# A change to a kernel

A Trainium2 kernel in Tile for eight cores. Each change is traced through the code before it is run; then its result is given, and at the end why.

## The inputs

From the reference program:

~~~python
kernel_name = 'mk_vit_tower_d2_tok_img1024_r4_cc9b58'
~~~

The reference program's inputs, by name, type and shape, before any split over the cores:

~~~text
x: bfloat16 [128, 3, 64, 64]
L0_tok_W: bfloat16 [256, 768]
L0_tok_b: bfloat16 [256]
L0_tok_pos_emb: bfloat16 [16, 256]
L0_attn_W_attn: bfloat16 [256, 768]
L0_attn_b_attn: bfloat16 [768]
L0_attn_W_proj: bfloat16 [256, 256]
L0_attn_b_proj: bfloat16 [256]
L0_ffn_gate_w: bfloat16 [8, 256]
L0_ffn_gate_b: bfloat16 [8]
L0_ffn_w0: bfloat16 [8, 512, 256]
L0_ffn_b0: bfloat16 [8, 512]
L0_ffn_w1: bfloat16 [8, 512, 256]
L0_ffn_b1: bfloat16 [8, 512]
L0_ffn_w2: bfloat16 [8, 256, 512]
L0_ffn_b2: bfloat16 [8, 256]
L1_attn_W_qkv: bfloat16 [256, 768]
L1_attn_b_qkv: bfloat16 [768]
L1_attn_W_proj: bfloat16 [256, 256]
L1_attn_b_proj: bfloat16 [256]
L1_ffn_Wr: bfloat16 [256, 9]
L1_ffn_Wg: bfloat16 [9, 256, 704]
L1_ffn_Wu: bfloat16 [9, 256, 704]
L1_ffn_Wd: bfloat16 [9, 704, 256]
~~~

## The kernel

This version passes the check below.

~~~python
import numpy as np
import ml_dtypes
from concourse import mybir
from concourse import bass
from concourse.kernels.custom_comms.mesh import tile_mesh_allgather_device
BF = mybir.dt.bfloat16
F16 = mybir.dt.float16
F32 = mybir.dt.float32
ALU = mybir.AluOpType
ACT = mybir.ActivationFunctionType
AX = mybir.AxisListType
CORES = ("core_a", "core_b", "hbm")
GROUPS = [list(range(8))]
def input_shard_spec():
    return {
        "x": (CORES, None, None, None),
        "L0_ffn_w0": (CORES, None, None),
        "L0_ffn_w1": (CORES, None, None),
        "L0_ffn_w2": (CORES, None, None),
    }
def _consts():
    bf = ml_dtypes.bfloat16
    p = np.arange(128)
    ident = np.eye(128, dtype=np.float32)
    mask = np.repeat((p[:, None] // 16 == np.arange(8)[None, :]).astype(np.float32), 16, axis=1)
    sel = np.zeros((128, 128), np.float32)
    for n in range(16):
        sel[n] = p % 16 == n
    sel[16] = 1.0
    q = p % 16
    k = np.arange(16)
    causal = np.where(k[None, :] > q[:, None], -1e30, 0.0)
    alibi = np.zeros((128, 2, 16), np.float32)
    for m in range(2):
        h = p // 16 + 8 * m
        slope = 2.0 ** -(h + 1.0)
        alibi[:, m] = np.where(k[None, :] > q[:, None], -1e30, 4.0 * slope[:, None] * (k[None, :] - q[:, None]))
    rot = np.zeros((128, 16, 128), np.float32)
    freqs = 10000.0 ** (-2.0 * np.arange(8) / 16)
    for t in range(16):
        for c in range(0, 128, 2):
            a = t * freqs[(c % 16) // 2]
            cs, sn = np.cos(a), np.sin(a)
            rot[c, t, c] = cs
            rot[c + 1, t, c] = -sn
            rot[c, t, c + 1] = sn
            rot[c + 1, t, c + 1] = cs
    packed = np.concatenate([ident, sel, alibi.reshape(128, 32), causal.astype(np.float32)], axis=1).astype(bf)
    return packed, np.concatenate([ident, mask], axis=1).astype(np.float16), rot.reshape(128, 2048).astype(np.float16)
def kernel(tc, ins, outs):
    nc = tc.nc
    out = outs[0]
    packed_np, p16_np, rot_np = _consts()
    packed_d = nc.inline_tensor(packed_np, name="packed_consts")
    p16_d = nc.inline_tensor(p16_np, name="p16_consts")
    rot_d = nc.inline_tensor(rot_np, name="rot_const")
    with tc.block(name="body", schedule_with_timeline_sim=True):
        with tc.sbuf_pool(name="w", bufs=1) as wp, tc.sbuf_pool(name="s", bufs=2) as sp, tc.psum_pool(name="ps", bufs=1) as pp:
            packed = wp.tile([128, 304], BF, name="packed")
            nc.scalar.dma_start(out=packed[:], in_=packed_d[:, :])
            xt = wp.tile([128, 3, 512], BF, name="xt", tag="qbd0")
            nc.sync.dma_start(out=xt[:], in_=ins["x"][:, :, :, :].flatten().rearrange("(j p f) -> p j f", j=3, p=128))
            wtok = wp.tile([128, 2, 768], BF, name="wtok", tag="pbd0")
            nc.scalar.dma_start(out=wtok[:], in_=ins["L0_tok_W"][:, :].rearrange("(a p) f -> p a f", p=128))
            wn_ = wp.tile([128, 3072], BF, name="wn_", tag="w8")
            w0n = wn_[:, 0:1024].rearrange("p (a d) -> p a d", a=4)
            w1n = wn_[:, 1024:2048].rearrange("p (a d) -> p a d", a=4)
            w2n = wn_[:, 2048:3072].rearrange("p (a d) -> p a d", a=2)
            nc.sync.dma_start(out=w1n, in_=ins["L0_ffn_w1"][0].rearrange("(a p) d -> p a d", p=128))
            nc.sync.dma_start(out=w0n, in_=ins["L0_ffn_w0"][0].rearrange("(a p) d -> p a d", p=128))
            nc.sync.dma_start(out=w2n, in_=ins["L0_ffn_w2"][0].rearrange("(a p) h -> p a h", p=128))
            oneh = wp.tile([8, 8, 128], F16, name="oneh")
            neghalf = wp.tile([128, 1], F32, name="neghalf")
            nc.gpsimd.memset(neghalf[:], -0.5)
            warm = wp.tile([128, 1], F32, name="warm")
            nc.scalar.activation(warm[:], neghalf[:], ACT.Exp)
            p16 = wp.tile([128, 256], F16, name="p16")
            nc.sync.dma_start(out=p16[:], in_=p16_d[:, :])
            ident = packed[:, 0:128]
            sel = packed[:, 128:256]
            alibi = packed[:, 256:288].rearrange("p (m k) -> p m k", m=2)
            causal = packed[:, 288:304]
            id16 = p16[:, 0:128]
            mask = p16[:, 128:256].rearrange("p (a b) -> p a b", a=8)
            posb = wp.tile([128, 256], BF, name="posb")
            nc.vector.memset(posb[:], 0.0)
            nc.gpsimd.dma_start(out=posb[0:16], in_=ins["L0_tok_pos_emb"][:, :])
            nc.gpsimd.dma_start(out=posb[16:17], in_=ins["L0_tok_b"][:].rearrange("(a f) -> a f", a=1))
            wqkv = [wp.tile([128, 2, 768], BF, name=f"wqkv{l}") for l in range(2)]
            wproj = [wp.tile([128, 2, 256], BF, name=f"wproj{l}") for l in range(2)]
            nc.sync.dma_start(out=wqkv[0][:], in_=ins["L0_attn_W_attn"][:, :].rearrange("(a p) f -> p a f", p=128))
            nc.sync.dma_start(out=wproj[0][:], in_=ins["L0_attn_W_proj"][:, :].rearrange("(a p) f -> p a f", p=128))
            rowsb = wp.tile([128, 2, 768], BF, name="rowsb")
            nc.vector.memset(rowsb[:], 0.0)
            ones1 = wp.tile([128, 128], BF, name="ones1")
            nc.vector.memset(ones1[:], 0.0)
            nc.vector.memset(ones1[0:1], 1.0)
            gb = wp.tile([128, 8], BF, name="gb")
            nc.vector.memset(gb[:], 0.0)
            bpr = wp.tile([1, 2, 256], BF, name="bpr")
            brows = wp.tile([66, 128], BF, name="brows")
            brv = [brows[64:66], wp.tile([2, 128], BF, name="brow1")[:]]
            gw = wp.tile([8, 256], BF, name="gw")
            b2 = wp.tile([128, 256], BF, name="b2")
            nc.gpsimd.memset(b2[:], 0.0)
            cwTs = [wp.tile([128, 128], F16, name=f"cwT{g}") for g in range(2)]
            for g in range(2):
                nc.gpsimd.memset(cwTs[g][:], 0.0)
            def small_loads(l, q):
                nm, pj = (("L0_attn_b_attn", "L0_attn_b_proj"), ("L1_attn_b_qkv", "L1_attn_b_proj"))[l]
                q.dma_start(out=rowsb[0:1, l, 0:512], in_=ins[nm][0:512].rearrange("(a f) -> a f", a=1))
                q.dma_start(out=brv[l], in_=ins[nm][512:768].rearrange("(c p) -> c p", p=128))
                q.dma_start(out=bpr[0:1, l], in_=ins[pj][:].rearrange("(a f) -> a f", a=1))
            small_loads(0, nc.gpsimd)
            nc.gpsimd.dma_start(out=brows[0:32], in_=ins["L0_ffn_b0"][:, :].rearrange("e (c p) -> (e c) p", p=128))
            nc.gpsimd.dma_start(out=brows[32:64], in_=ins["L0_ffn_b1"][:, :].rearrange("e (c p) -> (e c) p", p=128))
            nc.sync.dma_start(out=gw[:], in_=ins["L0_ffn_gate_w"][:, :])
            nc.gpsimd.dma_start(out=gb[0:1], in_=ins["L0_ffn_gate_b"][:].rearrange("(a f) -> a f", a=1))
            nc.sync.dma_start(out=b2[0:8], in_=ins["L0_ffn_b2"][:, :])
            wr = wp.tile([128, 2, 9], BF, name="wr")
            rot = wp.tile([128, 16, 128], F16, name="rot")
            wg = wp.tile([128, 2, 6336], BF, name="wg")
            wu = wp.tile([128, 2, 6336], BF, name="wu")
            wd = wp.tile([128, 50, 256], BF, name="wd")
            wz = wp.tile([128, 4, 256], BF, name="wz")
            nc.vector.memset(wz[0:64], 0.0)
            def load_l1():
                gt = wp.tile([1, 16], BF, name="gt")
                gate = nc.sync.dma_start(out=gt[:], in_=wTa[0:1, 0, 0:16])
                def ld(dst, src):
                    nc.sync.dma_start(out=dst, in_=src)
                with tc.issue_after(gate.ins):
                    ld(wqkv[1][:], ins["L1_attn_W_qkv"][:, :].rearrange("(a p) f -> p a f", p=128))
                    small_loads(1, nc.sync)
                    ld(rot[:], rot_d[:, :].rearrange("p (t f) -> p t f", t=16))
                    ld(wproj[1][:], ins["L1_attn_W_proj"][:, :].rearrange("(a p) f -> p a f", p=128))
                    ld(wr[:], ins["L1_ffn_Wr"][:, :].rearrange("(a p) e -> p a e", p=128))
                    wdf = ins["L1_ffn_Wd"][:, :, :].rearrange("e h d -> (e h) d")
                    for e in range(9):
                        o = 704 * e
                        ld(wg[:, :, o:o + 704], ins["L1_ffn_Wg"][e].rearrange("(a p) f -> p a f", p=128))
                        ld(wu[:, :, o:o + 704], ins["L1_ffn_Wu"][e].rearrange("(a p) f -> p a f", p=128))
                        if e % 2 == 0:
                            c0 = 11 * e // 2
                            n = min(11, 49 - c0)
                            ld(wd[:, c0:c0 + n], wdf[128 * c0:128 * (c0 + n)].rearrange("(a p) d -> p a d", p=128))
                            if e < 8:
                                r = 704 * (e + 1)
                                ld(wz[64:128, e // 2], wdf[r:r + 64])
                            else:
                                ld(wd[0:64, 49], wdf[6272:6336])
            def pbank(shape, dt, tag, bufs):
                return pp.tile(shape, dt, name="p_" + tag, tag=tag, bufs=bufs)
            marks = {}
            def layernorm_T(g, key, bank):
                def S_(shape, dt, name):
                    return sp.tile(shape, dt, name=name, tag=name + key, bufs=1)
                st = S_([128, 6], F32, "st")
                nc.vector.bn_stats(st[:], h[g][:])
                mv = S_([128, 2], F32, "mv")
                nc.vector.bn_aggr(mv[:], st[:])
                rs = S_([128, 1], F32, "rs")
                ve = S_([128, 1], F32, "ve")
                nc.gpsimd.tensor_scalar(ve[:], mv[:, 1:2], 1e-5, None, ALU.add)
                nc.gpsimd.tensor_tensor(rs[:], ve[:], neghalf[:], ALU.pow)
                xn = S_([128, 256], F16, "xn")
                nc.vector.tensor_scalar(xn[:], h[g][:], mv[:, 0:1], rs[:], ALU.subtract, ALU.mult)
                pt = pbank([128, 2, 128], F16, bank, 1)
                for c in range(2):
                    nc.tensor.transpose(pt[:, c], xn[:, 128 * c:128 * c + 128], id16)
                xnT = S_([128, 2, 128], F16, "xnT")
                nc.vector.tensor_copy(xnT[:], pt[:])
                return xnT
            def attention(l, g):
                def S_(shape, dt, name):
                    return sp.tile(shape, dt, name=name, tag=f"{name}a{g}", bufs=1)
                W = wqkv[l]
                xnT = layernorm_T(g, f"a{g}", f"m{g}")
                ps = pbank([128, 4, 128], F32, f"m{g}", 1)
                for j in range(4):
                    biased = l == 1 or j < 2
                    if biased:
                        nc.tensor.matmul(ps[:, j], rowsb[:, l, 128 * j:128 * j + 128], ones1[:], start=True, stop=False)
                    for c in range(2):
                        nc.tensor.matmul(ps[:, j], W[:, c, 128 * j:128 * j + 128], xnT[:, c], start=c == 0 and not biased, stop=c == 1)
                qk = S_([128, 4, 128], F16, "qk")
                nc.vector.tensor_copy(qk[:, 0:2], ps[:, 0:2])
                nc.scalar.copy(qk[:, 2:4], ps[:, 2:4])
                if l == 1:
                    ps = pbank([128, 4, 8, 16], F32, f"m{g}", 1)
                    for t in range(16):
                        nc.tensor.matmul(
                            ps[:, :, :, t], rot[:, t], qk[:].rearrange("p j (i t) -> p j i t", t=16)[:, :, :, t],
                            start=True, stop=True, skip_group_check=True,
                        )
                    qk = S_([128, 4, 128], F16, "qr")
                    nc.vector.tensor_copy(qk[:, 0:2], ps[:, 0:2].rearrange("p j i t -> p j (i t)"))
                    nc.scalar.copy(qk[:, 2:4], ps[:, 2:4].rearrange("p j i t -> p j (i t)"))
                qbd = wp.tile([128, 2, 8, 8, 16], F16, name="qbd", tag=f"qbd{g}")
                for m in range(2):
                    nc.vector.tensor_tensor(
                        qbd[:, m],
                        qk[:, m].rearrange("p (i q) -> p i q", q=16).unsqueeze(2).broadcast_to([128, 8, 8, 16]),
                        mask.unsqueeze(1).broadcast_to([128, 8, 8, 16]), ALU.mult,
                    )
                V = S_([128, 16, 17], F16, "V")
                nc.gpsimd.memset(V[:, :, 16:17], 1.0)
                pv = pbank([128, 16, 16], F32, f"m{g}", 1)
                for c in range(2):
                    nc.tensor.matmul(pv[:].rearrange("p a b -> p (a b)"), xnT[:, c], W[:, c, 512:768], start=c == 0, stop=c == 1)
                nc.scalar.copy(V[:, :, 0:16], pv[:])
                S = pbank([128, 2, 8, 16], F32, f"m{g}", 1)
                bm = alibi.unsqueeze(2).broadcast_to([128, 2, 8, 16]) if l == 0 else causal.unsqueeze(1).broadcast_to([128, 16, 16])
                nc.tensor.matmul(S[:], ident, bm, start=True, stop=False, skip_group_check=True)
                for m in range(2):
                    for i in range(8):
                        marks[f"s{l}{g}"] = nc.tensor.matmul(S[:, m, i], qbd[:, m, i].rearrange("p a b -> p (a b)"), qk[:, 2 + m, 16 * i:16 * i + 16], start=False, stop=True, skip_group_check=True).ins
                Sv = S[:].rearrange("p m i k -> p (m i) k")
                mx = S_([128, 16], F32, "mx")
                nc.vector.tensor_reduce(mx[:], Sv, AX.X, ALU.max)
                sc = S_([128, 16, 16], F32, "sc")
                nc.vector.tensor_tensor(sc[:], Sv, mx[:].unsqueeze(2).broadcast_to([128, 16, 16]), ALU.subtract)
                P = S_([128, 256], F16, "P")
                nc.scalar.activation(P[:], sc[:].rearrange("p a b -> p (a b)"), ACT.Exp, scale=0.25)
                if l == 0 and g == 1:
                    nc.scalar.activation(warm[:], P[:, 0:1], ACT.Silu)
                pt = pbank([128, 2, 128], F16, f"m{g}", 1)
                for m in range(2):
                    nc.tensor.transpose(pt[:, m], P[:, 128 * m:128 * m + 128], id16)
                PT = S_([128, 256], F16, "PT")
                nc.vector.tensor_copy(PT[:], pt[:].rearrange("p a b -> p (a b)"))
                pbd = wp.tile([128, 16, 8, 16], F16, name="pbd", tag=f"pbd{g}")
                for m in range(2):
                    nc.vector.tensor_tensor(
                        pbd[:, 8 * m:8 * m + 8],
                        PT[:, 128 * m:128 * m + 128].rearrange("p (h q) -> p h q", q=16).unsqueeze(2).broadcast_to([128, 8, 8, 16]),
                        mask.unsqueeze(1).broadcast_to([128, 8, 8, 16]), ALU.mult,
                    )
                O = pbank([128, 16, 17], F32, f"m{g}", 1)
                for hh in range(16):
                    nc.tensor.matmul(O[:, hh], pbd[:, hh].rearrange("p a b -> p (a b)"), V[:, hh], start=True, stop=True, skip_group_check=True)
                ri = S_([128, 16], F32, "ri")
                nc.vector.reciprocal(ri[:], O[:, :, 16])
                On = S_([128, 256], F16, "On")
                nc.vector.tensor_tensor(On[:].rearrange("p (a b) -> p a b", b=16), O[:, :, 0:16], ri[:].unsqueeze(2).broadcast_to([128, 16, 16]), ALU.mult)
                pt2 = pbank([128, 2, 128], F16, f"m{g}", 1)
                for c in range(2):
                    nc.tensor.transpose(pt2[:, c], On[:, 128 * c:128 * c + 128], id16)
                oT = S_([128, 2, 128], F16, "oT")
                nc.scalar.copy(oT[:], pt2[:])
                ps = pbank([128, 256], F32, f"m{g}", 1)
                nc.tensor.matmul(ps[:], ones1[:], rowsb[:, l, 512:768], start=True, stop=False)
                for c in range(2):
                    nc.tensor.matmul(ps[:], oT[:, c], wproj[l][:, c], start=False, stop=c == 1)
                nc.vector.tensor_tensor(h[g][:], h[g][:], ps[:], ALU.add)
            def router(lg_ps, E, S_):
                lg = S_([128, E], F32, "lg")
                nc.vector.tensor_copy(lg[:], lg_ps)
                m8 = S_([128, 8], F32, "m8")
                nc.vector.max(m8[:], lg[:])
                df = S_([128, 1], F32, "df")
                nc.vector.tensor_tensor(df[:], m8[:, 0:1], m8[:, 1:2], ALU.subtract)
                th = S_([128, 1], F32, "th")
                nc.scalar.activation(th[:], df[:], ACT.Tanh, scale=0.5)
                wd_ = S_([128, 1], F32, "wd_")
                nc.vector.tensor_scalar(wd_[:], th[:], -0.5, 0.5, ALU.mult, ALU.add)
                t1 = S_([128, E], F32, "t1")
                nc.vector.tensor_scalar(t1[:], lg[:], m8[:, 0:1], th[:], ALU.is_ge, ALU.mult)
                t2 = S_([128, E], F32, "t2")
                nc.vector.tensor_scalar(t2[:], lg[:], m8[:, 1:2], None, ALU.is_ge)
                cw = S_([128, E], F32, "cw")
                nc.vector.scalar_tensor_tensor(cw[:], t1[:], wd_[:], t2[:], ALU.add, ALU.mult)
                return cw
            def ffn0(g):
                def S_(shape, dt, name):
                    return sp.tile(shape, dt, name=name, tag=f"{name}f{g}", bufs=1)
                xnT = layernorm_T(g, f"f{g}", "r")
                ps = pbank([128, 8], F32, "r", 1)
                nc.tensor.matmul(ps[:], ones1[:], gb[:], start=True, stop=False)
                for c in range(2):
                    nc.tensor.matmul(ps[:], xnT[:, c], gwT[:, c], start=False, stop=c == 1)
                cw = router(ps[:], 8, S_)
                cwh = S_([128, 8], F16, "cwh")
                nc.vector.tensor_copy(cwh[:], cw[:])
                pt = pbank([8, 128], F16, "r", 1)
                nc.tensor.transpose(pt[:], cwh[:], id16)
                cwT = cwTs[g]
                nc.vector.tensor_copy(cwT[0:8], pt[:])
                cwB = wp.tile([128, 8, 128], F16, name="cwB", tag=("w8", "wtm")[g])
                for q in range(2):
                    ps = pbank([128, 4, 128], F32, "r", 1)
                    for s in range(4):
                        nc.tensor.matmul(ps[:, s], oneh[:, 4 * q + s], cwT[0:8], start=True, stop=True, skip_group_check=True)
                    nc.scalar.copy(cwB[:, 4 * q:4 * q + 4], ps[:])
                yield
                po = pbank([128, 256], F32, "o", 1)
                nc.tensor.matmul(po[:], cwT[:], b2[:], start=True, stop=False)
                for e in range(8):
                    act = wp.tile([128, 4, 128], F16, name="act", tag="act", bufs=5)
                    p0 = pbank([128, 4, 128], F32, "x", 4)
                    p1 = pbank([128, 4, 128], F32, "x", 4)
                    for j, ps in ((0, p1), (1, p0)):
                        for hc in range(4):
                            for c in range(2):
                                o = 1024 * j + 512 * c + 128 * hc
                                marks[f"f0{g}"] = nc.tensor.matmul(ps[:, hc], wTa[:, e, o:o + 128], xnT[:, c], start=c == 0, stop=c == 1).ins
                    sl = sp.tile([128, 4, 128], F16, name="sl4", bufs=3)
                    for hc in range(4):
                        nc.scalar.activation(sl[:, hc], p1[:, hc], ACT.Silu, bias=biasT[:, 32 + 4 * e + hc:33 + 4 * e + hc])
                    for hc in range(4):
                        nc.vector.scalar_tensor_tensor(act[:, hc], p0[:, hc], biasT[:, 4 * e + hc:4 * e + hc + 1], sl[:, hc], ALU.add, ALU.mult)
                    nc.gpsimd.tensor_tensor(act[:], act[:], cwB[:, e].unsqueeze(1).broadcast_to([128, 4, 128]), ALU.mult)
                    for hc in range(4):
                        nc.tensor.matmul(po[:], act[:, hc], wTb[:, e, 256 * hc:256 * hc + 256], start=False, stop=e == 7 and hc == 3)
                nc.vector.tensor_tensor(h[g][:], h[g][:], po[:], ALU.add)
            def ffn1(g):
                def S_(shape, dt, name):
                    return sp.tile(shape, dt, name=name, tag=f"{name}f{g}", bufs=1)
                xnT = layernorm_T(g, f"f{g}", "r")
                ps = pbank([128, 9], F32, "r", 1)
                for c in range(2):
                    nc.tensor.matmul(ps[:], xnT[:, c], wr[:, c], start=c == 0, stop=c == 1)
                cw = router(ps[:], 9, S_)
                yield
                po = None
                for u in range(13):
                    n = 4 if u < 12 else 2
                    act = wp.tile([128, 4, 128], F16, name="act", tag="act", bufs=5)
                    p0 = pbank([128, 4, 128], F32, "x", 4)
                    p1 = pbank([128, 4, 128], F32, "x", 4)
                    for wt, ps in ((wg, p1), (wu, p0)):
                        for s in range(n):
                            f = 4 * u + s
                            M = min(128, 6336 - 128 * f)
                            for c in range(2):
                                marks[f"f1{g}"] = nc.tensor.matmul(ps[0:M, s], wt[:, c, 128 * f:128 * f + M], xnT[:, c], start=c == 0, stop=c == 1).ins
                    sl = sp.tile([128, 4, 128], F16, name="sl4", bufs=3)
                    for a, b, M in ((0, n, 128),) if u < 12 else ((0, 1, 128), (1, 2, 64)):
                        nc.scalar.activation(sl[0:M, a:b], p1[0:M, a:b], ACT.Silu)
                        nc.vector.tensor_tensor(act[0:M, a:b], p0[0:M, a:b], sl[0:M, a:b], ALU.mult)
                    for s in range(n):
                        f = 4 * u + s
                        r = f % 11
                        e = 2 * (f // 11)
                        if r == 0:
                            po = pbank([128, 256], F32, "o", 1)
                        if r == 5:
                            nc.tensor.matmul(po[:], act[0:64, s], wd[0:64, f], start=False, stop=True)
                            nc.vector.scalar_tensor_tensor(h[g][:], po[:], cw[:, e:e + 1], h[g][:], ALU.mult, ALU.add)
                            if e < 8:
                                po = pbank([128, 256], F32, "o", 1)
                                nc.tensor.matmul(po[:], act[:, s], wz[:, e // 2], start=True, stop=False)
                        else:
                            nc.tensor.matmul(po[:], act[:, s], wd[:, f], start=r == 0, stop=r == 10)
                            if r == 10:
                                nc.vector.scalar_tensor_tensor(h[g][:], po[:], cw[:, e + 1:e + 2], h[g][:], ALU.mult, ALU.add)
            xp = wp.tile([128, 3, 4, 128], BF, name="xp", tag="qbd1")
            for j in range(3):
                nc.vector.tensor_copy(
                    xp[:, j].rearrange("p x (a b) -> p x a b", a=8),
                    xt[:, j].rearrange("p (a x b) -> p x a b", a=8, x=4),
                )
            pTs = wp.tile([128, 3, 2, 256], BF, name="pTs", tag="pbd1")
            wTs = wp.tile([128, 6, 256], BF, name="wTs")
            for nx in range(4):
                tmp = pbank([128, 3, 128], BF, "x", 4)
                for j in range(3):
                    nc.tensor.transpose(tmp[:, j], xp[:, j, nx], ident)
                tv = tmp[:].rearrange("p a b -> p (a b)").rearrange("p (i c y a) -> p c i y a", i=16, c=3, y=4)
                for c in range(3):
                    eng = nc.vector.tensor_copy if c != 1 else nc.scalar.copy
                    eng(pTs[:, c].rearrange("p a (i y x) -> p x i y a", y=4, x=4)[:, nx], tv[:, c])
            for f in range(3):
                tmp = pbank([128, 2, 2, 128], BF, "x", 4)
                for s in range(2):
                    for a in range(2):
                        nc.tensor.transpose(tmp[:, s, a], wtok[:, a, 128 * (2 * f + s):128 * (2 * f + s) + 128], ident)
                eng = nc.vector.tensor_copy if f % 2 else nc.scalar.copy
                eng(wTs[:, 2 * f:2 * f + 2].rearrange("p a b -> p (a b)"), tmp[:].rearrange("p s a b -> p (s a b)"))
            h = [wp.tile([128, 256], F32, name=f"h{g}") for g in range(2)]
            for g in range(2):
                ps = pbank([128, 256], F32, f"m{g}", 1)
                for f in range(6):
                    nc.tensor.matmul(ps[:], pTs[:, f // 2, f % 2, 128 * g:128 * g + 128], wTs[:, f], start=f == 0, stop=False)
                nc.tensor.matmul(ps[:], sel, posb[:], start=False, stop=True)
                nc.vector.tensor_copy(h[g][:], ps[:])
            wTm = wp.tile([128, 2048], BF, name="wTm", tag="wtm")
            wTn = wp.tile([128, 1024], BF, name="wTn")
            for j, wn in enumerate((w1n, w0n)):
                for c in range(2):
                    tmp = pbank([128, 4, 128], BF, "x", 4)
                    for a in range(4):
                        nc.tensor.transpose(tmp[:, a], wn[:, a, 128 * c:128 * c + 128], ident)
                    eng = nc.vector.tensor_copy if c else nc.scalar.copy
                    eng(wTm[:, 1024 * j + 512 * c:1024 * j + 512 * c + 512], tmp[:].rearrange("p a b -> p (a b)"))
            for hh in range(2):
                tmp = pbank([128, 2, 2, 128], BF, "x", 4)
                for s in range(2):
                    for a in range(2):
                        k = 2 * hh + s
                        nc.tensor.transpose(tmp[:, s, a], w2n[:, a, 128 * k:128 * k + 128], ident)
                eng = nc.vector.tensor_copy if hh else nc.scalar.copy
                eng(wTn[:, 512 * hh:512 * hh + 512], tmp[:].rearrange("p s a b -> p (s a b)"))
            wTa = wp.tile([128, 8, 2048], BF, name="wTa")
            wTb = wp.tile([128, 8, 1024], BF, name="wTb")
            with tc.collective(replica_groups=GROUPS, shared_outs=[wTa[:], wTb[:]], sems=2) as cc:
                ia = cc.remote_dma_broadcast_einops(wTa[:], wTm[:], remote_sem=cc.sems[0], repeat="R p f -> S p R f")
                ib = cc.remote_dma_broadcast_einops(wTb[:], wTn[:], remote_sem=cc.sems[1], repeat="R p f -> S p R f")
                cc.wait_inc(cc.sems[0], ia, acquire=[wTa[:]])
                cc.wait_inc(cc.sems[1], ib, acquire=[wTb[:]])
            load_l1()
            biasT = wp.tile([128, 66], F32, name="biasT")
            bvT = wp.tile([128, 4], BF, name="bvT")
            tb = pbank([128, 66], BF, "r", 1)
            tc.keep_in_program_order(nc.tensor.transpose(tb[:], brows[:], ident[0:66, 0:66]))
            nc.vector.tensor_copy(biasT[:], tb[:])
            nc.vector.tensor_copy(bvT[:, 0:2], tb[:, 64:66])
            gwT = wp.tile([128, 2, 8], BF, name="gwT")
            tg = pbank([128, 2, 8], BF, "r", 1)
            for c in range(2):
                nc.tensor.transpose(tg[:, c], gw[:, 128 * c:128 * c + 128], ident[0:8, 0:8])
            nc.vector.tensor_copy(gwT[:], tg[:])
            def out_bias(l):
                if l:
                    tv = pbank([128, 2], BF, "r", 1)
                    nc.tensor.transpose(tv[:], brv[1], ident[0:2, 0:2])
                    nc.vector.tensor_copy(bvT[:, 2:4], tv[:])
                ps = pbank([1, 256], F32, "r", 1)
                for c in range(2):
                    nc.tensor.matmul(ps[:], bvT[:, 2 * l + c:2 * l + c + 1], wproj[l][:, c], start=c == 0, stop=c == 1)
                nc.vector.tensor_tensor(rowsb[0:1, l, 512:768], ps[:], bpr[0:1, l], ALU.add)
            f0 = [ffn0(g) for g in range(2)]
            f1 = [ffn1(g) for g in range(2)]
            out_bias(0)
            attention(0, 0)
            nc.vector.tensor_copy(oneh[:], id16[0:8, 0:8].unsqueeze(2).broadcast_to([8, 8, 128]))
            next(f0[0])
            with tc.issue_after(marks["s00"]):
                attention(0, 1)
            next(f0[1])
            next(f0[0], None)
            out_bias(1)
            attention(1, 0)
            next(f1[0])
            with tc.issue_after(marks["f00"]):
                next(f0[1], None)
            attention(1, 1)
            next(f1[1])
            of = out[:, :, :].rearrange("(r g i) n d -> g (i n) r d", r=8, g=2)
            def emit(g):
                hb = wp.tile([128, 256], BF, name=f"hb{g}")
                nc.vector.tensor_copy(hb[:], h[g][:])
                allh = wp.tile([128, 8, 256], BF, name=f"allh{g}", tag=f"qbd{g}")
                tile_mesh_allgather_device(tc, allh[:], hb[:], "R p f -> S p R f", replica_groups=GROUPS)
                nc.sync.dma_start(out=of[g], in_=allh[:])
            next(f1[0], None)
            emit(0)
            with tc.issue_after(marks["f10"]):
                next(f1[1], None)
            emit(1)
~~~

## The check

Each version is built for the chip and then run in the instruction-level simulator with its race detector on. The run must end, and the outputs must be finite and agree with the reference within bounds. A version can fail by a data race, a semaphore race, a deadlock, NaN or inf, wrong values, a read of memory that it has not written, or a refusal by the build. The simulator fills memory that was never written with NaN and refuses most reads of bytes that still belong to an earlier tile. Tile gives a tile its slot at its first write; tiles of one tag take their slots in the order in which the code first writes them, while other ready work may be reordered; a deadlock over slots is found when the kernel is built.

## Change 1, to the kernel above

~~~diff
--- before.py
+++ after.py
@@ -11,6 +11,7 @@
 AX = mybir.AxisListType
 CORES = ("core_a", "core_b", "hbm")
 GROUPS = [list(range(8))]
+SLOTS = 64
 def input_shard_spec():
     return {
         "x": (CORES, None, None, None),
@@ -46,7 +47,9 @@
             rot[c, t, c + 1] = sn
             rot[c + 1, t, c + 1] = cs
     packed = np.concatenate([ident, sel, alibi.reshape(128, 32), causal.astype(np.float32)], axis=1).astype(bf)
-    return packed, np.concatenate([ident, mask], axis=1).astype(np.float16), rot.reshape(128, 2048).astype(np.float16)
+    tri = (p[:, None] < p[None, :]).astype(np.float32)
+    slots = np.tile(np.arange(SLOTS) - 1000.0, (128, 1))
+    return packed, np.concatenate([ident, mask, tri, slots], axis=1).astype(np.float16), rot.reshape(128, 2048).astype(np.float16)
 def kernel(tc, ins, outs):
     nc = tc.nc
     out = outs[0]
@@ -69,12 +72,11 @@
             nc.sync.dma_start(out=w1n, in_=ins["L0_ffn_w1"][0].rearrange("(a p) d -> p a d", p=128))
             nc.sync.dma_start(out=w0n, in_=ins["L0_ffn_w0"][0].rearrange("(a p) d -> p a d", p=128))
             nc.sync.dma_start(out=w2n, in_=ins["L0_ffn_w2"][0].rearrange("(a p) h -> p a h", p=128))
-            oneh = wp.tile([8, 8, 128], F16, name="oneh")
             neghalf = wp.tile([128, 1], F32, name="neghalf")
             nc.gpsimd.memset(neghalf[:], -0.5)
             warm = wp.tile([128, 1], F32, name="warm")
             nc.scalar.activation(warm[:], neghalf[:], ACT.Exp)
-            p16 = wp.tile([128, 256], F16, name="p16")
+            p16 = wp.tile([128, 384 + SLOTS], F16, name="p16")
             nc.sync.dma_start(out=p16[:], in_=p16_d[:, :])
             ident = packed[:, 0:128]
             sel = packed[:, 128:256]
@@ -82,6 +84,8 @@
             causal = packed[:, 288:304]
             id16 = p16[:, 0:128]
             mask = p16[:, 128:256].rearrange("p (a b) -> p a b", a=8)
+            tri = p16[:, 256:384]
+            slots = p16[:, 384:384 + SLOTS]
             posb = wp.tile([128, 256], BF, name="posb")
             nc.vector.memset(posb[:], 0.0)
             nc.gpsimd.dma_start(out=posb[0:16], in_=ins["L0_tok_pos_emb"][:, :])
@@ -92,6 +96,8 @@
             nc.sync.dma_start(out=wproj[0][:], in_=ins["L0_attn_W_proj"][:, :].rearrange("(a p) f -> p a f", p=128))
             rowsb = wp.tile([128, 2, 768], BF, name="rowsb")
             nc.vector.memset(rowsb[:], 0.0)
+            ones16 = wp.tile([128, 128], F16, name="ones16")
+            nc.vector.memset(ones16[:], 1.0)
             ones1 = wp.tile([128, 128], BF, name="ones1")
             nc.vector.memset(ones1[:], 0.0)
             nc.vector.memset(ones1[0:1], 1.0)
@@ -119,11 +125,11 @@
             nc.sync.dma_start(out=b2[0:8], in_=ins["L0_ffn_b2"][:, :])
             wr = wp.tile([128, 2, 9], BF, name="wr")
             rot = wp.tile([128, 16, 128], F16, name="rot")
-            wg = wp.tile([128, 2, 6336], BF, name="wg")
-            wu = wp.tile([128, 2, 6336], BF, name="wu")
-            wd = wp.tile([128, 50, 256], BF, name="wd")
-            wz = wp.tile([128, 4, 256], BF, name="wz")
-            nc.vector.memset(wz[0:64], 0.0)
+            wg = wp.tile([128, 2, 6400], BF, name="wg")
+            wu = wp.tile([128, 2, 6400], BF, name="wu")
+            wd = wp.tile([128, 9, 6, 256], BF, name="wd")
+            nc.gpsimd.memset(wg[:, :, 6336:6400], 0.0)
+            nc.gpsimd.memset(wu[:, :, 6336:6400], 0.0)
             def load_l1():
                 gt = wp.tile([1, 16], BF, name="gt")
                 gate = nc.sync.dma_start(out=gt[:], in_=wTa[0:1, 0, 0:16])
@@ -135,20 +141,12 @@
                     ld(rot[:], rot_d[:, :].rearrange("p (t f) -> p t f", t=16))
                     ld(wproj[1][:], ins["L1_attn_W_proj"][:, :].rearrange("(a p) f -> p a f", p=128))
                     ld(wr[:], ins["L1_ffn_Wr"][:, :].rearrange("(a p) e -> p a e", p=128))
-                    wdf = ins["L1_ffn_Wd"][:, :, :].rearrange("e h d -> (e h) d")
                     for e in range(9):
                         o = 704 * e
                         ld(wg[:, :, o:o + 704], ins["L1_ffn_Wg"][e].rearrange("(a p) f -> p a f", p=128))
                         ld(wu[:, :, o:o + 704], ins["L1_ffn_Wu"][e].rearrange("(a p) f -> p a f", p=128))
-                        if e % 2 == 0:
-                            c0 = 11 * e // 2
-                            n = min(11, 49 - c0)
-                            ld(wd[:, c0:c0 + n], wdf[128 * c0:128 * (c0 + n)].rearrange("(a p) d -> p a d", p=128))
-                            if e < 8:
-                                r = 704 * (e + 1)
-                                ld(wz[64:128, e // 2], wdf[r:r + 64])
-                            else:
-                                ld(wd[0:64, 49], wdf[6272:6336])
+                        ld(wd[:, e, 0:5], ins["L1_ffn_Wd"][e, 0:640].rearrange("(a p) d -> p a d", p=128))
+                        ld(wd[0:64, e, 5], ins["L1_ffn_Wd"][e, 640:704])
             def pbank(shape, dt, tag, bufs):
                 return pp.tile(shape, dt, name="p_" + tag, tag=tag, bufs=bufs)
             marks = {}
@@ -170,12 +168,12 @@
                     nc.tensor.transpose(pt[:, c], xn[:, 128 * c:128 * c + 128], id16)
                 xnT = S_([128, 2, 128], F16, "xnT")
                 nc.vector.tensor_copy(xnT[:], pt[:])
-                return xnT
+                return xn, xnT
             def attention(l, g):
                 def S_(shape, dt, name):
                     return sp.tile(shape, dt, name=name, tag=f"{name}a{g}", bufs=1)
                 W = wqkv[l]
-                xnT = layernorm_T(g, f"a{g}", f"m{g}")
+                _, xnT = layernorm_T(g, f"a{g}", f"m{g}")
                 ps = pbank([128, 4, 128], F32, f"m{g}", 1)
                 for j in range(4):
                     biased = l == 1 or j < 2
@@ -274,7 +272,7 @@
             def ffn0(g):
                 def S_(shape, dt, name):
                     return sp.tile(shape, dt, name=name, tag=f"{name}f{g}", bufs=1)
-                xnT = layernorm_T(g, f"f{g}", "r")
+                _, xnT = layernorm_T(g, f"f{g}", "r")
                 ps = pbank([128, 8], F32, "r", 1)
                 nc.tensor.matmul(ps[:], ones1[:], gb[:], start=True, stop=False)
                 for c in range(2):
@@ -313,47 +311,124 @@
                     for hc in range(4):
                         nc.tensor.matmul(po[:], act[:, hc], wTb[:, e, 256 * hc:256 * hc + 256], start=False, stop=e == 7 and hc == 3)
                 nc.vector.tensor_tensor(h[g][:], h[g][:], po[:], ALU.add)
+            route = {}
             def ffn1(g):
                 def S_(shape, dt, name):
                     return sp.tile(shape, dt, name=name, tag=f"{name}f{g}", bufs=1)
-                xnT = layernorm_T(g, f"f{g}", "r")
+                xn, xnT = layernorm_T(g, f"f{g}", "r")
                 ps = pbank([128, 9], F32, "r", 1)
                 for c in range(2):
                     nc.tensor.matmul(ps[:], xnT[:, c], wr[:, c], start=c == 0, stop=c == 1)
-                cw = router(ps[:], 9, S_)
+                lg = S_([128, 9], F32, "lg")
+                nc.vector.tensor_copy(lg[:], ps[:])
+                m8 = S_([128, 8], F32, "m8")
+                nc.vector.max(m8[:], lg[:])
+                chosen = S_([128, 9], F16, "chosen")
+                nc.vector.tensor_scalar(chosen[:], lg[:], m8[:, 1:2], None, ALU.is_ge)
+                pos = pbank([128, 9], F32, "r", 1)
+                nc.tensor.matmul(pos[:], tri, chosen[:], start=True, stop=True)
+                place = S_([128, 9], F16, "place")
+                nc.vector.scalar_tensor_tensor(place[:], chosen[:], -1000.0, pos[:], ALU.mult, ALU.add)
+                onehot = wp.tile([128, 2048], F16, name="onehot", tag=f"pbd{g}")
+                pick = onehot[:, 0:9 * SLOTS].rearrange("p (e s) -> p e s", e=9)
+                gf = onehot[:, 9 * SLOTS:18 * SLOTS]
+                give = gf.rearrange("p (e s) -> p e s", e=9)
+                giveT = onehot[:, 18 * SLOTS:18 * SLOTS + 640].rearrange("p (k t) -> p k t", k=5)
+                nc.vector.tensor_tensor(
+                    pick, slots.unsqueeze(1).broadcast_to([128, 9, SLOTS]),
+                    place[:].unsqueeze(2).broadcast_to([128, 9, SLOTS]), ALU.is_equal,
+                )
+                xg = wp.tile([128, 9, 2, SLOTS], F16, name="xg", tag=f"qbd{g}")
+                for k, (a, b) in enumerate(((0, 1), (1, 5), (5, 9))):
+                    n = (b - a) * SLOTS
+                    ps = pbank([128, 2, n], F32, "x", 4)
+                    for c in range(2):
+                        nc.tensor.matmul(ps[:, c], xn[:, 128 * c:128 * c + 128], pick[:, a:b].rearrange("p e s -> p (e s)"), start=True, stop=True, skip_group_check=True)
+                    for c in range(2):
+                        eng = nc.scalar.copy if c else nc.vector.tensor_copy
+                        eng(xg[:, a:b, c], ps[:, c].rearrange("p (e s) -> p e s", e=b - a))
+                df = S_([128, 1], F32, "df")
+                nc.vector.tensor_tensor(df[:], m8[:, 0:1], m8[:, 1:2], ALU.subtract)
+                th = S_([128, 1], F32, "th")
+                nc.scalar.activation(th[:], df[:], ACT.Tanh, scale=0.5)
+                wd_ = S_([128, 1], F32, "wd_")
+                nc.vector.tensor_scalar(wd_[:], th[:], -0.5, 0.5, ALU.mult, ALU.add)
+                t1 = S_([128, 9], F32, "t1")
+                nc.vector.tensor_scalar(t1[:], lg[:], m8[:, 0:1], th[:], ALU.is_ge, ALU.mult)
+                cw = S_([128, 9], F32, "cw")
+                nc.vector.scalar_tensor_tensor(cw[:], t1[:], wd_[:], chosen[:], ALU.add, ALU.mult)
+                nc.gpsimd.tensor_tensor(give, pick, cw[:].unsqueeze(2).broadcast_to([128, 9, SLOTS]), ALU.mult)
+                pt = pbank([128, 5, 128], F16, "r", 1)
+                for k in range(5):
+                    w = min(128, 9 * SLOTS - 128 * k)
+                    nc.tensor.transpose(pt[0:w, k], gf[:, 128 * k:128 * k + w], id16)
+                nc.scalar.copy(giveT[:, 0:4], pt[:, 0:4])
+                nc.scalar.copy(giveT[0:64, 4], pt[0:64, 4])
+                cnt = pbank([128, 9], F32, "r", 1)
+                nc.tensor.matmul(cnt[:], ones16, chosen[:], start=True, stop=True)
+                full = S_([128, 1], F32, "full")
+                nc.vector.tensor_reduce(full[:], cnt[:], AX.X, ALU.max)
+                route[g] = (xnT, cw, place, full)
                 yield
                 po = None
-                for u in range(13):
-                    n = 4 if u < 12 else 2
-                    act = wp.tile([128, 4, 128], F16, name="act", tag="act", bufs=5)
-                    p0 = pbank([128, 4, 128], F32, "x", 4)
-                    p1 = pbank([128, 4, 128], F32, "x", 4)
+                out_ps = pbank([128, 256], F32, f"m{g}", 1)
+                for e in range(9):
+                    p0 = pbank([128, 6, SLOTS], F32, "x", 4)
+                    p1 = pbank([128, 6, SLOTS], F32, "x", 4)
                     for wt, ps in ((wg, p1), (wu, p0)):
-                        for s in range(n):
-                            f = 4 * u + s
-                            M = min(128, 6336 - 128 * f)
+                        for k in range(6):
+                            o = 704 * e + 128 * k
                             for c in range(2):
-                                marks[f"f1{g}"] = nc.tensor.matmul(ps[0:M, s], wt[:, c, 128 * f:128 * f + M], xnT[:, c], start=c == 0, stop=c == 1).ins
-                    sl = sp.tile([128, 4, 128], F16, name="sl4", bufs=3)
-                    for a, b, M in ((0, n, 128),) if u < 12 else ((0, 1, 128), (1, 2, 64)):
-                        nc.scalar.activation(sl[0:M, a:b], p1[0:M, a:b], ACT.Silu)
-                        nc.vector.tensor_tensor(act[0:M, a:b], p0[0:M, a:b], sl[0:M, a:b], ALU.mult)
-                    for s in range(n):
-                        f = 4 * u + s
-                        r = f % 11
-                        e = 2 * (f // 11)
-                        if r == 0:
-                            po = pbank([128, 256], F32, "o", 1)
-                        if r == 5:
-                            nc.tensor.matmul(po[:], act[0:64, s], wd[0:64, f], start=False, stop=True)
-                            nc.vector.scalar_tensor_tensor(h[g][:], po[:], cw[:, e:e + 1], h[g][:], ALU.mult, ALU.add)
-                            if e < 8:
-                                po = pbank([128, 256], F32, "o", 1)
-                                nc.tensor.matmul(po[:], act[:, s], wz[:, e // 2], start=True, stop=False)
-                        else:
-                            nc.tensor.matmul(po[:], act[:, s], wd[:, f], start=r == 0, stop=r == 10)
-                            if r == 10:
-                                nc.vector.scalar_tensor_tensor(h[g][:], po[:], cw[:, e + 1:e + 2], h[g][:], ALU.mult, ALU.add)
+                                marks[f"f1{g}"] = nc.tensor.matmul(ps[:, k], wt[:, c, o:o + 128], xg[:, e, c], start=c == 0, stop=c == 1).ins
+                    act = wp.tile([128, 6, SLOTS], F16, name="act1", tag="act", bufs=5)
+                    sl = sp.tile([128, 6, SLOTS], F16, name="sl6", tag="sl4", bufs=3)
+                    nc.scalar.activation(sl[:], p1[:], ACT.Silu)
+                    nc.vector.tensor_tensor(act[:], p0[:], sl[:], ALU.mult)
+                    s = e % 2
+                    if s == 0:
+                        po = pbank([128, 2, 2, SLOTS], F32, "o", 1)
+                    for c in range(2):
+                        for k in range(6):
+                            K = 64 if k == 5 else 128
+                            nc.tensor.matmul(po[:, c, s], wd[0:K, e, k, 128 * c:128 * c + 128], act[0:K, k], start=k == 0, stop=k == 5)
+                    if s == 1 or e == 8:
+                        W = 64 * (s + 1)
+                        yT = sp.tile([128, 2, 2 * SLOTS], F16, name="yT", bufs=2)
+                        nc.vector.tensor_copy(yT[:, :, 0:W], po[:, :, 0:s + 1].rearrange("p c s w -> p c (s w)"))
+                        pt = pbank([128, 2, 128], F16, "o", 1)
+                        for c in range(2):
+                            nc.tensor.transpose(pt[0:W, c], yT[:, c, 0:W], id16)
+                        y = sp.tile([128, 256], F16, name="y", bufs=2)
+                        nc.scalar.copy(y[0:W], pt[0:W].rearrange("p a b -> p (a b)"))
+                        nc.tensor.matmul(out_ps[:], giveT[0:W, e // 2], y[0:W], start=e == 1, stop=e == 8)
+                    if e == 2:
+                        yield
+                nc.vector.tensor_tensor(h[g][:], h[g][:], out_ps[:], ALU.add)
+            def dense1(g):
+                xnT, cw, place, _ = route[g]
+                t = sp.tile([128, 9], F32, name="lt")
+                nc.vector.tensor_scalar(t[:], place[:], SLOTS - 1000.0, None, ALU.is_ge)
+                left = sp.tile([128, 9], F32, name="left")
+                nc.vector.scalar_tensor_tensor(left[:], place[:], -500.0, t[:], ALU.is_lt, ALU.mult)
+                nc.vector.tensor_tensor(left[:], left[:], cw[:], ALU.mult)
+                for e in range(9):
+                    po = pbank([128, 256], F32, "o", 1)
+                    for a, b in ((0, 4), (4, 6)):
+                        p0 = pbank([128, 4, 128], F32, "x", 4)
+                        p1 = pbank([128, 4, 128], F32, "x", 4)
+                        for wt, ps in ((wg, p1), (wu, p0)):
+                            for k in range(a, b):
+                                o = 704 * e + 128 * k
+                                for c in range(2):
+                                    nc.tensor.matmul(ps[:, k - a], wt[:, c, o:o + 128], xnT[:, c], start=c == 0, stop=c == 1)
+                        act = wp.tile([128, 4, 128], F16, name="act2", tag="act", bufs=5)
+                        sl = sp.tile([128, 4, 128], F16, name="sl2", tag="sl4", bufs=3)
+                        nc.scalar.activation(sl[:, 0:b - a], p1[:, 0:b - a], ACT.Silu)
+                        nc.vector.tensor_tensor(act[:, 0:b - a], p0[:, 0:b - a], sl[:, 0:b - a], ALU.mult)
+                        for k in range(a, b):
+                            K = 64 if k == 5 else 128
+                            nc.tensor.matmul(po[:], act[0:K, k - a], wd[0:K, e, k], start=k == 0, stop=k == 5)
+                    nc.vector.scalar_tensor_tensor(h[g][:], po[:], left[:, e:e + 1], h[g][:], ALU.mult, ALU.add)
             xp = wp.tile([128, 3, 4, 128], BF, name="xp", tag="qbd1")
             for j in range(3):
                 nc.vector.tensor_copy(
@@ -361,7 +436,7 @@
                     xt[:, j].rearrange("p (a x b) -> p x a b", a=8, x=4),
                 )
             pTs = wp.tile([128, 3, 2, 256], BF, name="pTs", tag="pbd1")
-            wTs = wp.tile([128, 6, 256], BF, name="wTs")
+            wTs = wp.tile([128, 6, 256], BF, name="wTs", tag="wTs")
             for nx in range(4):
                 tmp = pbank([128, 3, 128], BF, "x", 4)
                 for j in range(3):
@@ -433,6 +508,7 @@
             f1 = [ffn1(g) for g in range(2)]
             out_bias(0)
             attention(0, 0)
+            oneh = wp.tile([8, 8, 128], F16, name="oneh", tag="wTs")
             nc.vector.tensor_copy(oneh[:], id16[0:8, 0:8].unsqueeze(2).broadcast_to([8, 8, 128]))
             next(f0[0])
             with tc.issue_after(marks["s00"]):
@@ -453,8 +529,19 @@
                 allh = wp.tile([128, 8, 256], BF, name=f"allh{g}", tag=f"qbd{g}")
                 tile_mesh_allgather_device(tc, allh[:], hb[:], "R p f -> S p R f", replica_groups=GROUPS)
                 nc.sync.dma_start(out=of[g], in_=allh[:])
-            next(f1[0], None)
+            for _ in f1[0]:
+                pass
+            with tc.issue_after(marks["f10"]):
+                next(f1[1])
+            over = wp.tile([1, 1], mybir.dt.int32, name="over")
+            most = wp.tile([1, 1], F32, name="most")
+            nc.vector.tensor_tensor(most[:], route[0][3][0:1], route[1][3][0:1], ALU.max)
+            nc.vector.tensor_scalar(over[:], most[:], SLOTS + 0.5, None, ALU.is_ge)
+            ov = nc.values_load(over[0:1, 0:1], min_val=0, max_val=1)
+            with tc.If(ov > 0):
+                for g in range(2):
+                    dense1(g)
             emit(0)
-            with tc.issue_after(marks["f10"]):
-                next(f1[1], None)
+            for _ in f1[1]:
+                pass
             emit(1)
~~~

### Trace

1. Hunks in order.
 - `SLOTS = 64`. `p16` grows from 256 to 448 F16 columns with `tri` and `slots`.
 - `oneh` moves to tag "wTs", late in the code. `ones16` is new.
 - `wg`, `wu` widen to 6400 columns with a gpsimd memset of 6336:6400. `wd` becomes [128, 9, 6, 256]. `wz` goes, and the `wd` loads become one pair per expert.
 - `layernorm_T` returns `xn, xnT`, and its callers unpack the pair.
 - `ffn1` is rewritten: routing into 64 slots, `onehot` on tag pbd{g}, `xg` on qbd{g}, PSUM tags x, r, o, m{g}, a new `route[g]`, and a second `yield` after `e == 2`.
 - `dense1` is new, using tags x, o, act, sl4.
 - The tail drains `f1[0]`, advances `f1[1]` once, loads a value, enters `tc.If`, runs `dense1` for both g, emits 0, drains `f1[1]`, emits 1.

2. Constants. `slots` holds -1000..-937. F16 is exact for integers up to 2048. `place = chosen * -1000 + pos`: a chosen token at position 0 gets -1000, one at position 63 gets -937, one at 64 gets -936, which matches no slot. An unchosen token gets 0..127, which matches none either. `tri[p, q] = p < q` as the stationary operand gives out[q] = the sum over p < q, an exclusive prefix count. Routing is right.

3. Views of `onehot`. 18*64 = 1152, plus 640 = 1792, at most 2048. `pick` takes 0:576, `gf` 576:1152, `giveT` 1152:1792. The transposes have k = 0..4, widths 128, 128, 128, 128, 64. The copies fill giveT[:, 0:4] and giveT[0:64, 4]. The reads are `giveT[0:W, e // 2]`, with e = 1, 3, 5, 7 at W = 128 and e = 8 at index 4 with W = 64. Nothing unwritten is read.

4. Gather. k = 0 has n = 64; k = 1 and 2 have n = 256, so [128, 2, 256] F32 is exactly 2048 bytes, one bank. Each c is a single start/stop matmul, so a bit clear harms nothing. `xg[:, a:b, c]` covers experts 0, 1..4, 5..8.

5. Expert weights. For k = 5 at e = 0, columns 640:768 run into expert 1's first 64, which are loaded; at e = 8, 5632+640+128 = 6400, and the tail comes from the memset. The down matmul uses K = 64 for k = 5, so rows 64:128 never contribute. `wd[0:64, e, 5]` is loaded and its other half is unread. `p0`, `p1` take 6*64*4 = 1536 bytes. Closed.

6. Bare operand: `nc.tensor.matmul(cnt[:], ones16, chosen[:], ...)` passes the tile itself where other lines write `ones1[:]`. Whether the builder accepts a tile there is not in the printed lines. It stays open and carries no verdict.

7. `oneh` on tag "wTs": `wTs` is last read by the patch matmuls that make `h`. `oneh` is first written after `attention(0, 0)` and needs 8*128*2 = 2048 bytes of a 3072-byte slot. The slot comes free without needing `oneh`.

8. SBUF total, padded to 32 bytes.
 - Pool w: packed 608; qbd 8192; pbd 8192; w8 6144; neghalf and warm 64; p16 896; posb 512; wqkv 6144; wproj 2048; rowsb 3072; ones 512; gb 32; bpr 1024; brows and brow1 512; gw and b2 1024; cwT 512; wr 64; rot 4096; wg, wu, wd 78848; gt 32; act 5120; wTs 3072; h 2048; wtm 4096; wTn 2048; wTa and wTb 49152; biasT, bvT, gwT 352; hb 1024; over and most 64. Sum 189504.
 - Pool s: layernorm 4608; attention 11584; ffn 1024; sl4 3072; yT and y 2048; lt and left 256. Sum 22592.
 - Total 212096. The Trainium skill's SBUF page leaves about 208 KiB. It fits by about 700, barring buffers inside the unseen allgather helper.

9. PSUM has x 4, m0, m1, r, o: eight banks. Is `out_ps` on m{g} free? For g = 0 attention(1, 0) is finished with m0; for g = 1 m1 is last used by attention(1, 1), which is traced before. It starts at `e == 1` and stops at e = 8, with no other group in that bank. Closed for each half on its own.

10. Bank "o" in `ffn1`. `s = e % 2`, and at s = 0 `po = pbank([128, 2, 2, SLOTS], F32, "o", 1)`. At e = 0 po is made and half 0 written; at e = 1 half 1 is written, `yT` reads po, then `pt` takes "o", is read by `y`, and is released. At e = 2 a new po is made and half 0 is written by 12 matmuls; s = 0 and e is not 8, so nothing evacuates it. Then `if e == 2: yield`. The generator therefore stops while po is live: its half 1 matmuls and its reader, the `yT` copy, belong to e = 3.

11. Which generator is left there? `for _ in f1[0]` runs through both yields, so po of g = 0 is evacuated. For g = 1 the earlier `next(f1[1])` after attention(1, 1) stopped at the first yield; the one under `issue_after(marks["f10"])` executes e = 0, 1, 2 and stops at the second. Next comes `tc.If(ov > 0)` with `dense1(0)` and `dense1(1)`, and only later `for _ in f1[1]`, which starts with e = 3.

12. Inside the If, `dense1` writes `po = pbank([128, 256], F32, "o", 1)`. Tag "o" has one slot, held by the e = 2 po of g = 1. Its release depends on all its accessors, the e = 3 matmuls and `yT` copy included, and these are traced after the If. Can the scheduler lift e = 3 above the If? The e = 3 `po` matmuls need `act`, which needs `p0`, `p1` on tag x and `act1` on tag act. First writes of one tag go in code order, and `dense1` writes its x, act and sl4 tiles first, inside the If. The If is scheduled as one unit, so no part of `dense1` can run ahead of the rest. The If needs "o"; "o" needs e = 3; e = 3 needs x tiles that come after the If's. That is a cycle.

13. Does the run-time condition help? The slot demand exists in the instruction stream whether or not `ov` is 1, because the allocation is made when the kernel is built. It does not help.

14. Remaining places, briefly. `over` and `most` are written before the load. `left` is place at or above -936 and below -500, times cw: exactly the overflowed tokens. `h[0]` is updated in `dense1` before `emit(0)`. No further fault appears.

15. Weighing. The certain item is the live one-slot "o" tile across the If (steps 10 to 12), met on every schedule and found at slot allocation. The bare `ones16` could in principle be refused sooner, but nothing printed shows that. The forecast is a deadlock over slots reported when the kernel is built.

Verdict before the run: it deadlocks (chance of passing: 4 in 100).

### Result

The version deadlocked.

~~~text
concourse.bass_interp.DeadlockException: Deadlock detected!
Tile p_o_2165 (needed by I-2159, BassTileConditionalBlock from kernel.py::541) is waiting for a slot of tag 'o' of pool 'ps' (bufs=1); all of that tag's slots are held by p_o_2128.
If the tiles on a line above must be live at the same time, raise bufs= for their tag or give some of them another tag.
Core 0, ins I-2963, InstTensorCopy from kernel.py::528 deadlocked waiting for instruction I-2560, InstTensorScalarPtr from kernel.py::431 to complete in instruction I-2963
Core 0, ins I-2969, InstRemoteDMABroadcastHostgenTriggerAnt from custom_comms/mesh.py::144 deadlocked waiting for instruction I-2963, InstTensorCopy from kernel.py::528 to complete in instruction I-2969
Core 0, ins I-2970, InstRemoteWaitInc from custom_comms/mesh.py::156 deadlocked waiting for instruction I-2969, InstRemoteDMABroadcastHostgenTriggerAnt from custom_comms/mesh.py::144 to complete in instruction I-2970
Core 0, ins I-2971, InstDMACopy from kernel.py::531 deadlocked waiting for instruction I-2970, InstRemoteWaitInc from custom_comms/mesh.py::156 to complete in instruction I-2971
Core 0, ins I-2974, InstMatmult from kernel.py::382 deadlocked waiting for instruction I-2951, InstMatmult from kernel.py::423 to start in instruction I-2974
Core 0, ins I-2975, InstMatmult from kernel.py::382 deadlocked waiting for instruction I-2974, InstMatmult from kernel.py::382 to start in instruction I-2975
Core 0, ins I-2975, InstMatmult from kernel.py::382 deadlocked waiting for instruction I-2951, InstMatmult from kernel.py::423 to start in instruction I-2975
Core 0, ins I-2976, InstMatmult from kernel.py::382 deadlocked waiting for instruction I-2975, InstMatmult from kernel.py::382 to start in instruction I-2976
Core 0, ins I-2977, InstMatmult from kernel.py::38
~~~

## Trying a fix

Step 12 already found this fault: p_o_2165 is the `po` of `dense1` needed by I-2159, and p_o_2128, holding tag 'o', is the half-filled one of `f1[1]`. The yield must follow an odd expert's evacuation; `e == 3` keeps experts 0 to 2 before the If.

~~~diff
--- before.py
+++ after.py
@@ -402,5 +402,5 @@
                         nc.scalar.copy(y[0:W], pt[0:W].rearrange("p a b -> p (a b)"))
                         nc.tensor.matmul(out_ps[:], giveT[0:W, e // 2], y[0:W], start=e == 1, stop=e == 8)
-                    if e == 2:
+                    if e == 3:
                         yield
                 nc.vector.tensor_tensor(h[g][:], h[g][:], out_ps[:], ALU.add)
~~~

At `e == 3` both halves of `po` are written, `yT` and `y` are copied out, and tag 'o' is free for `dense1`. Only `out_ps` stays live across the If, on m1, which `dense1` never uses. No bytes are added, since only the pause moves. The remaining risk is a fault further on, such as another slot demand of the If or a race around it, which the deadlock could have hidden. Chance of passing: 82 in 100.

The patched version passed the check.

The run confirms that moving the pause cures the fault for the check; the patched version was not run on a chip. The change keeps its second yield, but expert 3 of `f1[1]` now comes before the If. The "must" in the try is too strong, since `if s == 1 or e == 8` evacuates `po` at e = 8 too. "Only `out_ps` stays live" holds for PSUM alone: in SBUF `xg` and `onehot` of g = 1 stay live too, on tags that `dense1` never allocates. That p_o_2128 is the `po` of `f1[1]` is read from the code.

## Why change 1 failed

The deciding rule comes from the Tile rules and the message: a tile that holds the only slot of its tag must not stay live across a block that needs that tag, when its release waits for accessors that are traced after the block and cannot go ahead of it. The block is scheduled as one unit, and here the accessors need tiles of tag "x" that come after the block's.

Before the change nothing could meet this. `ffn1` had a single `yield`, placed before `po = None`, and there was no conditional block, so the generator never paused with a tile of tag "o" live.

On a chip. The build stops while the instructions are being ordered, so no program exists and nothing reaches a chip.

The trace in hindsight. The forecast was right, and steps 10 to 12 decided it. One count is false: step 8 gives the ffn tiles of pool s 1024 bytes, but they take 960, since `router` now runs only with E = 8 and `t2` needs 32 bytes, not 64, for each g. The space total is therefore 189504 + 22528 = 212032 bytes, about 800 below the limit of about 212,800, and the conclusion that it fits stands. Two doubts rested on unseen code: the bare `ones16` operand of step 6 and the helper's own buffers in step 8. The patched version keeps both and passes, so both are settled for this build and simulator. The run showed no second fault behind the first.

To carry over. When a generator is paused so that a conditional block can be placed between its halves, list the tiles live at that yield, in PSUM and SBUF. For each tag that the block allocates, check that they leave it enough slots, or that their remaining accessors can run before the block.
